# A change to a kernel

A Trainium2 kernel in Tile for eight cores. Each change is traced through the code before it is run; then its result is given, and at the end why.

## The inputs

From the reference program:

~~~python
kernel_name = 'mk_adaln_d2_jaxref_r8_e6a54d'
~~~

The reference program's inputs, by name, type and shape, before any split over the cores:

~~~text
L0_attn_x: bfloat16 [8, 512, 128]
L0_attn_W_qkv: bfloat16 [128, 384]
L0_attn_b_qkv: bfloat16 [384]
L0_attn_W_out: bfloat16 [128, 128]
L0_attn_b_out: bfloat16 [128]
L0_ffn_gate_w: bfloat16 [8, 128]
L0_ffn_rms_w: bfloat16 [128]
L0_ffn_W1: bfloat16 [8, 352, 128]
L0_ffn_W2: bfloat16 [8, 352, 128]
L0_ffn_W3: bfloat16 [8, 128, 352]
L0_c: bfloat16 [8, 128]
L0_wmod: bfloat16 [128, 768]
L1_attn_Wq: bfloat16 [128, 128]
L1_attn_bq: bfloat16 [128]
L1_attn_Wk: bfloat16 [128, 128]
L1_attn_bk: bfloat16 [128]
L1_attn_Wv: bfloat16 [128, 1024]
L1_attn_bv: bfloat16 [1024]
L1_attn_gamma: bfloat16 [128]
L1_attn_beta: bfloat16 [128]
L1_ffn_w_gate: bfloat16 [352, 128]
L1_ffn_w_up: bfloat16 [352, 128]
L1_ffn_w_down: bfloat16 [128, 352]
L1_c: bfloat16 [8, 128]
L1_wmod: bfloat16 [128, 768]
~~~

## The kernel

This version passes the check below. Parts that the changes do not touch are left out, as marked.

~~~python
import contextlib
import math
import ml_dtypes
import numpy as np
import concourse.bass as bass
from concourse import mybir
BF = mybir.dt.bfloat16
FH = mybir.dt.float16
F32 = mybir.dt.float32
U16 = mybir.dt.uint16
I32 = mybir.dt.int32
ALU = mybir.AluOpType
ACT = mybir.ActivationFunctionType
AX = mybir.AxisListType
E = mybir.EngineType
# ... lines 16 to 28 left out
        self.free = dict.fromkeys("DTAP", 0.0)
# ... lines 30 to 34 left out
    def add(self, gen, prio=0.0, t=0.0):
        self.chains.append({"g": gen, "prio": prio, "end": t, "base": t, "eng": None, "op": None, "n": len(self.chains), "held": []})
# ... lines 37 to 94 left out
def D(n, x=1, ptr=0):
    return ("D", n / (960.0 * x) + 0.066 + 0.06 * ptr)
def T(n, m=0):
    return ("T", n / 1200.0 + 0.02 + 0.11 * m)
def A(n):
    return ("A", n * 0.000833 + 0.055)
def P(n, ns=2.3):
    return ("P", n * ns / 1000.0 + 0.09)
def par(op):
    return op + (0,)
# ... lines 105 to 111 left out
def _constants():
    ident = np.eye(128)
    pos = np.arange(512)
    sub = (pos % 128) // 16
    rows = np.zeros((19, 512))
    rows[0] = 1.0
    rows[1] = pos - 256
    rows[2] = 1.0
    for b in range(8):
        rows[3 + b] = -512.0 * (sub < b)
        rows[11 + b] = sub == b
    selq = np.zeros((19, 4, 128))
    selk = np.zeros((19, 4, 128))
    for h in range(16):
        slope = 2.0 ** (-0.5 * (h + 1)) * math.sqrt(8.0)
        g, i = divmod(h, 4)
# ... lines 128 to 137 left out
    return ident, rows, np.concatenate([selq.reshape(19, 512), selk.reshape(19, 512)], 1)
class K:
    def __init__(self, tc, ins, outs):
        self.tc, self.nc, self.ins, self.outs = tc, tc.nc, ins, outs
    def load(self):
        nc, ins, cp = self.nc, self.ins, self.cp
        v, gp, sc, sy = nc.vector, nc.gpsimd, nc.scalar, nc.sync
        ident_np, rows_np, sel_np = _constants()
        T = lambda shape, dt, name: cp.tile(shape, dt, name=name)
        self.x = T([128, 4, 128], BF, "x")
        self.c = T([128, 2], BF, "c")
        self.ident = T([128, 128], BF, "ident")
        self.identf = T([128, 128], FH, "identf")
        self.wmod = T([128, 2, 768], BF, "wmod")
        self.wqkv = T([128, 384], BF, "wqkv")
        self.rows = T([128, 512], BF, "rows")
        self.sel = T([128, 2, 4, 4, 32], BF, "sel")
        self.warmt = T([128, 512], BF, "warmt")
        v.memset(self.warmt[:], 0.0)
        v.memset(self.sel[:], 0.0)
        v.memset(self.rows[:], 0.0)
        warm = T([128, 1], F32, "warm")
        v.memset(warm[:], 0.0)
        sc.activation(warm[:], warm[:], ACT.Tanh)
        self.wgu = T([128, 2, 3, 128], BF, "wgu")
        self.wdn = T([128, 384], BF, "wdn")
        gp.memset(self.wgu[:, :, 2, :], 0.0)
# ... lines 165 to 170 stand in the diff
        gp.memset(self.sel1[:], 0.0)
        self.wqk0 = T([128, 2, 4, 4, 32], BF, "wqk0")
        v.memset(self.wqk0[:], 0.0)
        self.v0 = T([128, 4, 16, 9], FH, "v0")
        v.memset(self.v0[:], 1.0)
        ps = self.psM.tile([128, 512], F32, name="psM")
        for _ in range(9):
            nc.tensor.matmul(ps[:], lhsT=self.warmt[:, 0:128], rhs=self.warmt[:], start=True, stop=True)
        self.moe_alloc()
        sy.dma_start(out=self.x[:], in_=ins["L0_attn_x"][0].rearrange("(t p) d -> p t d", p=128))
        sc.dma_start(out=self.c[:, 0:1], in_=ins["L0_c"][:, :].flatten().rearrange("(p f) -> p f", f=1))
        sc.dma_start(out=self.wmod[:, 0, :], in_=ins["L0_wmod"][:, :])
        sy.dma_start(out=self.ident[:], in_=nc.inline_tensor(_bf(ident_np), name="c_ident")[:])
        sy.dma_start(out=self.wqkv[:], in_=ins["L0_attn_W_qkv"][:, :])
        sy.dma_start(out=self.sel[0:19].rearrange("p a g i j -> p (a g i j)"), in_=nc.inline_tensor(_bf(sel_np), name="c_sel")[:])
        sy.dma_start(out=self.rows[0:19, :], in_=nc.inline_tensor(_bf(rows_np), name="c_rows")[:])
        bqkv = ins["L0_attn_b_qkv"][:]
        for a in range(2):
            sy.dma_start(
# ... lines 190 to 201 stand in the diff
        sy.dma_start(out=self.wdn[:, 0:352], in_=ins["L1_ffn_w_down"][:, :])
        self.colb = T([128, 4], BF, "colb")
        for n, ap in enumerate((bqkv[256:384], ins["L0_ffn_rms_w"][:], ins["L1_attn_gamma"][:], ins["L1_attn_beta"][:])):
            sy.dma_start(out=self.colb[:, n:n + 1], in_=ap.rearrange("(p f) -> p f", f=1))
        self.cols = T([128, 4], F32, "cols")
        self.scb = T([128, 2], FH, "scb")
        self.bv0, self.rmsw, self.gam, self.bet = (self.cols[:, n:n + 1] for n in range(4))
        self.gw = T([8, 128], BF, "gw")
        sy.dma_start(out=self.gw[:], in_=ins["L0_ffn_gate_w"][:, :])
        self.w1T = T([128, 22, 128], BF, "w1T")
        self.w2T = T([128, 22, 128], BF, "w2T")
        self.w3T = T([128, 22, 128], BF, "w3T")
        self.w3 = T([128, 8, 352], BF, "w3")
        sy.dma_start(out=self.w3[:], in_=ins["L0_ffn_W3"][:, :, :].rearrange("e m n -> m e n"))
        for nm, t in (("L0_ffn_W1", self.w1T), ("L0_ffn_W2", self.w2T)):
            src = ins[nm][:, :, :].rearrange("e n d -> (e n) d")
            sy.dma_start_transpose(out=t[:].rearrange("p (o j) d -> p o (j d)", o=1), in_=src)
        sy.dma_start_transpose(out=self.w3T[:], in_=self.w3[:].rearrange("p e n -> p (e n)"))
        self.wqk1 = T([128, 2, 128], BF, "wqk1")
        sy.dma_start(out=self.wqk1[:, 0, :], in_=ins["L1_attn_Wq"][:, :])
        sy.dma_start(out=self.wqk1[:, 1, :], in_=ins["L1_attn_Wk"][:, :])
        self.wv1 = T([128, 1024], BF, "wv1")
# ... lines 224 to 229 stand in the diff
        v, sc = self.nc.vector, self.nc.scalar
        th = self.wp.tile([128, 1], F32, name="th_c")
        c = self.c[:, l:l + 1]
        yield A(50)
        sc.activation(th[:], c, ACT.Tanh, scale=0.5)
        s2 = self.wp.tile([128, 1], F32, name="s2_c")
        yield D(1)
        v.scalar_tensor_tensor(s2[:], th[:], 1.0, c, op0=ALU.add, op1=ALU.mult)
        yield D(1)
        v.tensor_scalar(self.scb[:, l:l + 1], s2[:], 0.5, None, op0=ALU.mult)
    def modulation(self):
        nc, cp = self.nc, self.cp
        yield "wait", "c0"
        yield from self.silu_c(0)
        yield "set", "scb0"
        yield "wait", "wmod0"
        yield "acq", "M"
        yield T(10)
        ps = self.psM.tile([128, 512], F32, name="psM")
        for j in range(2):
            nc.tensor.matmul(ps[:, j:j + 1], lhsT=self.wmod[:, 0, 128 * j:128 * j + 128], rhs=self.scb[:, 0:1], start=True, stop=True)
        self.sa0 = cp.tile([128, 1], F32, name="sa0")
        self.ca0 = cp.tile([128, 1], F32, name="ca0")
        yield D(1)
        nc.vector.tensor_copy(self.sa0[:], ps[:, 0:1])
        yield par(D(1))
        nc.vector.tensor_scalar(self.ca0[:], ps[:, 1:2], 1.0, None, op0=ALU.add)
        yield "rel", "M"
        yield "set", "mod"
    def modulation_bc(self, l, c0, n, plan):
        nc, cp = self.nc, self.cp
        v, sc = nc.vector, nc.scalar
        yield "acq", "M"
        yield T(128 * n)
        ps = self.psM.tile([128, 512], F32, name="psM")
        nc.tensor.matmul(ps[:, 0:128 * n], lhsT=self.scb[:, l:l + 1].to_broadcast([128, 128]), rhs=self.wmod[:, l, 128 * c0:128 * (c0 + n)], start=True, stop=True)
        raws = []
        for j, (kind, name) in enumerate(plan):
            src = ps[:, 128 * j:128 * j + 128]
            t = cp.tile([128, 128], F32, name=name)
            setattr(self, name, t)
            yield par(A(128)) if j else A(128)
            if kind == "plain":
                sc.copy(t[:], src)
            elif kind == "plus1":
                sc.activation(t[:], src, ACT.Identity, bias=1.0)
            else:
                raw = self.wp.tile([128, 128], F32, name="gate_r")
                sc.activation(raw[:], src, ACT.Identity, scale=2.0)
                raws.append((raw, t))
        yield "rel", "M"
        for raw, t in raws:
            sg = self.wp.tile([128, 128], F32, name="gate_s")
            yield D(128, 2)
            v.tensor_scalar(sg[:], raw[:], 0.0, -0.5, op0=ALU.is_ge, op1=ALU.add)
            m = self.wp.tile([128, 128], F32, name="gate_m")
            yield par(D(128))
            v.scalar_tensor_tensor(m[:], raw[:], -1.0, raw[:], op0=ALU.mult, op1=ALU.max)
            yield D(128)
            v.scalar_tensor_tensor(t[:], m[:], 0.5, sg[:], op0=ALU.max, op1=ALU.mult)
    def modulation_bc0(self):
        yield "wait", "scb0", "wmod0", "wout"
        yield from self.modulation_bc(0, 2, 4, [("gate", "ga0"), ("plain", "sb0"), ("plus1", "cb0"), ("gate", "gb0")])
        gp, cp = self.nc.gpsimd, self.cp
# ... lines 294 to 304 stand in the diff
        yield from self.silu_c(1)
        yield from self.modulation_bc(1, 0, 4, [("plain", "sa1"), ("plus1", "ca1"), ("gate", "ga1"), ("plain", "sb1")])
        yield from self.modulation_bc(1, 4, 2, [("plus1", "cb1"), ("gate", "gb1")])
        yield "set", "bc1"
    def rstd(self, dst, var, eps, scale=None):
        gp = self.nc.gpsimd
        n = var.shape[-1]
        yield P(20)
        gp.tensor_scalar(dst, var, 1.0 if scale is None else scale, eps, op0=ALU.mult, op1=ALU.add)
        yield ("P", 0.35 + 0.16 * n)
        gp.tensor_tensor(dst, dst, self.mhalf[:, 0:n], op=ALU.pow)
    def stats(self, src, nt, name):
# ... lines 317 to 319 left out
        for t in range(nt):
            yield par(D(128)) if t else D(128)
            v.bn_stats(st[:, t, :], src[:, t, :])
        for t in range(nt):
            yield par(D(8)) if t else D(8)
# ... lines 325 to 327 left out
    def normalize(self, dst, src, mv, rs, nt):
        for t in range(nt):
            yield par(D(128, 2, 1)) if t else D(128, 2, 1)
            self.nc.vector.tensor_scalar(dst[:, t, :], src[:, t, :], mv[:, t, 0:1], rs[:, t:t + 1], op0=ALU.subtract, op1=ALU.mult)
    def mod_ln(self, out, src, nt, scale, shift, name, eps=1e-5):
        v = self.nc.vector
        mv, rs = yield from self.stats(src, nt, name)
        yield from self.rstd(rs[:], mv[:, :, 1], eps)
        tmp = self.wp.tile([128, nt, 128], F32, name="mln" + name)
        for t in range(nt):
            yield par(D(128, 1, 1))
            v.scalar_tensor_tensor(tmp[:, t, :], src[:, t, :], mv[:, t, 0:1], scale[:], op0=ALU.subtract, op1=ALU.mult)
        for t in range(nt):
            yield par(D(128, 1, 1)) if t else D(128, 1, 1)
            v.scalar_tensor_tensor(out[:, t, :], tmp[:, t, :], rs[:, t:t + 1], shift[:], op0=ALU.mult, op1=ALU.add)
    def tposes(self, src, nt):
        ps = self.psM.tile([128, 1024], FH, name="psM")
        for t in range(nt):
            self.nc.tensor.transpose(ps[:, 128 * t:128 * t + 128], src[:, t, :], self.identf[:])
        return ps
    def l0_weights(self):
        v = self.nc.vector
        yield "wait", "ident"
        yield D(128, 4)
        v.tensor_copy(self.identf[:], self.ident[:])
        yield "set", "identf"
        yield "wait", "wqkv"
        for a in range(2):
            yield D(128, 4)
            v.tensor_copy(
                self.wqk0[:, a].rearrange("p g i j -> p (g i) j")[:, :, 0:8],
                self.wqkv[:, 128 * a:128 * a + 128].rearrange("p (h j) -> p h j", j=8),
            )
        yield "set", "wqk0"
        yield "wait", "colb"
        yield D(4)
        v.tensor_copy(self.cols[:], self.colb[:])
        yield "set", "cols"
    def l0_alloc(self):
# ... lines 367 to 372 stand in the diff
        v = self.nc.vector
        cs = slice(256 * hf, 256 * hf + 256)
        xs = self.x[:, 2 * hf:2 * hf + 2, :]
        yield "wait", "x"
        mv, rs = yield from self.stats(xs, 2, "a")
        yield from self.rstd(rs[:], mv[:, :, 1], 1e-5)
        n = self.wp.tile([128, 2, 128], FH, name="n0")
        yield from self.normalize(n, xs, mv, rs, 2)
        yield "wait", "identf"
        yield "acq", "M"
        yield T(256)
        ps = self.tposes(n, 2)
        yield "wait", "mod"
        yield D(256, 1, 1)
        v.tensor_scalar(self.hT[:, cs], ps[:, 0:256], self.ca0[:, 0:1], self.sa0[:, 0:1], op0=ALU.mult, op1=ALU.add)
        yield "rel", "M"
        yield "set", "hT%d" % hf
    def l0_qk(self, hf, g):
        nc = self.nc
        cs = slice(256 * hf, 256 * hf + 256)
        yield "wait", "hT%d" % hf, "wqk0", "sel"
        yield "acq", "M"
        yield T(1024)
        pq = self.psM.tile([128, 2, 256], F32, name="psM")
        for a in range(2):
            nc.tensor.matmul(pq[:, a, :], lhsT=self.wqk0[:, a, g].rearrange("p i j -> p (i j)"), rhs=self.hT[:, cs], start=True, stop=False)
            nc.tensor.matmul(pq[:, a, :], lhsT=self.sel[:, a, g].rearrange("p i j -> p (i j)"), rhs=self.rows[:, cs], start=False, stop=True)
        if hf == 0 and g == 0:
            yield A(256)
            nc.scalar.copy(self.qk[g][:, 0, cs], pq[:, 0, :])
            yield par(D(256))
            nc.vector.tensor_copy(self.qk[g][:, 1, cs], pq[:, 1, :])
        else:
            yield D(512)
            nc.vector.tensor_copy(self.qk[g][:, :, cs], pq[:])
        yield "rel", "M"
        yield "set", "qk%d%d" % (hf, g)
    def l0_v(self, hf):
        yield "wait", "hT%d" % hf
        yield "acq", "M"
        yield T(256)
        pv = self.psM.tile([128, 2, 128], F32, name="psM")
        for t in range(2):
            self.nc.tensor.matmul(pv[:, t, :], lhsT=self.hT[:, 256 * hf + 128 * t:256 * hf + 128 * t + 128], rhs=self.wqkv[:, 256:384], start=True, stop=True)
        yield D(256)
        self.nc.vector.tensor_copy(self.v0[:, 2 * hf:2 * hf + 2, :, 0:8], pv[:].rearrange("p t (h j) -> p t h j", j=8))
        yield "rel", "M"
        yield "set", "v0%d" % hf
# ... lines 421 to 427 stand in the diff
        diag = rnd == hf
        n = 384 if diag else 512
        for h in range(hf + 1):
            yield "wait", "qk%d%d" % (h, g)
        yield "acq", "S"
        yield "acq", "P%d" % n
        yield T(2 * n, 2 if diag else 1)
        S = self.psS.tile([128, 2, 512], F32, name="psS")
        for j in range(2):
            p0 = 32 * (i0 + j)
            for b in range(2):
                kt = 2 * rnd + b
                qs = q0 + 128 if (diag and b) else q0
                qn = q0 + 256 - qs
                col = 256 * b
                if diag:
                    te.matmul(S[:, j, col:col + 128], lhsT=qk[p0:p0 + 24, 1, 128 * kt:128 * kt + 128], rhs=qk[p0:p0 + 24, 0, qs:qs + 128], start=True, stop=True)
# ... lines 445 to 453 stand in the diff
            yield "set", "exp%d" % rnd
        if diag:
            db = P_[:].rearrange("p h (b q) -> p h b q", q=128)[:, :, 0:3:2, :]
            yield ("P", 0.58)
            gp.affine_select(out=db, in_=db, pattern=[[0, 2], [0, 2], [1, 128]], compare_op=ALU.is_ge, fill=0.0, base=0, channel_multiplier=-1)
        yield "set", "P%d%d%d" % (hf, pr, rnd)
    def l0_PV(self, hf):
        yield "wait", "v00"
        if hf:
            yield "wait", "v01"
        yield "acq", "O"
        po = self.po0[hf] = self.psO.tile([128, 2, 16, 9], F32, name="psO")
        for pr in range(8):
            ptiles = {}
            for rnd in range(hf + 1):
                yield "wait", "P%d%d%d" % (hf, pr, rnd)
                ptiles[rnd] = self.P0[hf, pr, rnd]
            yield T(200 if hf else 60, 1)
            for j in range(2):
                h = 2 * pr + j
                for t in range(2):
# ... lines 475 to 479 left out
                                    blocks.append((ptiles[rnd], 256, 2 * rnd + 1))
                            else:
                                blocks.append((ptiles[rnd], 256 * b + 128 * t, 2 * rnd + b))
                    for n, (P_, off, kt) in enumerate(blocks):
                        self.nc.tensor.matmul(po[:, t, h, :], lhsT=P_[:, j, off:off + 128], rhs=self.v0[:, kt, h, :], start=n == 0, stop=n == len(blocks) - 1)
            for rnd in range(hf + 1):
                yield "rel", "P%d" % (384 if rnd == hf else 512)
        v, te = self.nc.vector, self.nc.tensor
        ts = slice(2 * hf, 2 * hf + 2)
        yield D(32, 0.16)
        v.reciprocal(self.rinv0[:, ts, :], po[:, :, :, 8])
        att = self.wp.tile([128, 2, 16, 8], FH, name="att0")
# ... lines 492 to 498 stand in the diff
        aT = self.wp.tile([128, 256], FH, name="aT0")
        yield D(256)
        v.tensor_scalar(aT[:], ps[:, 0:256], self.bv0, None, op0=ALU.add)
        yield "rel", "M"
        yield "acq", "M"
        yield T(512)
# ... lines 505 to 515 stand in the diff
        self.w2x = {}
        for e in range(1, 8):
            rt, c = divmod(352 * e, 128)
            if c:
                t = cp.tile([128, 2, 128], BF, name="w2x%d" % e)
                self.nc.gpsimd.memset(t[:], 0.0)
                self.w2x[rt] = (e, t)
        self.yT = cp.tile([128, 512], FH, name="yT")
        self.yTe = cp.tile([128, 8, 512], FH, name="yTe")
        self.xg = cp.tile([128, 4, 128], F32, name="xg")
        self.x2 = cp.tile([128, 4, 128], F32, name="x2")
    def moe_weights(self):
        yield "wait", "gw"
        yield "acq", "M"
        yield T(8)
        ps = self.psM.tile([128, 1024], BF, name="psM")
        self.nc.tensor.transpose(ps[:, 0:8], self.gw[:], self.ident[0:8, 0:8])
        yield D(8)
        self.nc.vector.tensor_copy(self.gwT[:], ps[:, 0:8])
        yield "rel", "M"
        yield "set", "gwT"
        yield "wait", "w2T"
        gp = self.nc.gpsimd
        for e in range(1, 8):
            rt, c = divmod(352 * e, 128)
            if c:
                t = self.w2x[rt][1]
                yield P(64, 1.5)
                gp.tensor_copy(t[:, 0, 0:c], self.w2T[:, rt, 0:c])
                yield P(64, 1.5)
                gp.tensor_copy(t[:, 1, c:128], self.w2T[:, rt, c:128])
        yield "set", "w2x"
    def moe_pre(self, hf):
        nc = self.nc
        v, gp, te = nc.vector, nc.gpsimd, nc.tensor
# ... lines 551 to 555 left out
        yield from self.mod_ln(h2, self.x1[:, ts, :], 2, self.cb0, self.sb0, "b")
        ssq = self.wp.tile([128, 2], F32, name="ssq")
        junk = self.wp.tile(B3, BF, name="junk")
        for t in range(2):
            yield par(D(128)) if t else D(128)
# ... lines 561 to 576 left out
        pl = self.psM.tile([128, 512], F32, name="psM")
# ... lines 578 to 615 left out
    def moe_xg(self, hf):
        gp = self.nc.gpsimd
        ts = slice(2 * hf, 2 * hf + 2)
        yield "wait", "wf%d" % hf
        tmp = self.wp.tile([128, 2, 128], F32, name="xgt")
# ... lines 621 to 625 left out
    def moe_yTe(self, hf, ep):
        v, te = self.nc.vector, self.nc.tensor
# ... lines 628 to 632 left out
        pw = self.psM.tile([128, 2, 256], F32, name="psM")
# ... lines 634 to 640 left out
    def moe_up(self, hf, gi):
        v, sc, te = self.nc.vector, self.nc.scalar, self.nc.tensor
        cs = slice(256 * hf, 256 * hf + 256)
        yield "wait", "yT%d" % hf, "w1T", "w2x", "exp0", "exp1"
# ... lines 645 to 649 left out
        S = self.psS.tile([128, 2, 512], F32, name="psS")
# ... lines 651 to 670 left out
    def moe_down(self, hf):
        v = self.nc.vector
        ts = slice(2 * hf, 2 * hf + 2)
        yield "wait", "hm%d0" % hf, "w3T"
        yield "acq", "O"
        po = self.psO.tile([128, 2, 128], F32, name="psO")
# ... lines 677 to 685 left out
        tmp = self.wp.tile([128, 2, 128], F32, name="x2t")
# ... lines 687 to 695 left out
    def quant(self, src, P_, nb, out, name):
# ... lines 697 to 705 left out
        ri = op.tile([P_, nb], F32, name=name + "ri")
# ... lines 707 to 715 left out
        v.tensor_scalar(e[:], e[:], 1.0, MAGIC, op0=ALU.max, op1=ALU.mult)
        yield P(n, 2)
        g.tensor_tensor(xn[:], e[:], xn[:], op=ALU.add)
        yield P(n, 2)
        g.tensor_tensor(e[:], xn[:], e[:], op=ALU.subtract)
        yield P(n, 1.8)
        g.tensor_tensor(b(out), b(e[:]), s[:].unsqueeze(2).to_broadcast([P_, nb, 16]), op=ALU.mult)
        yield "set", name
    def quant_act(self, src, nb, out, eps, name, last):
        v, wp = self.nc.vector, self.wp
# ... lines 726 to 730 left out
        v.tensor_reduce(am[:], b(src), axis=AX.X, op=ALU.max, apply_absolute_value=True)
        s = wp.tile([128, nb], F32, name=name + "s")
        yield D(nb)
        v.tensor_scalar(s[:], am[:], NUDGE / 6.0, eps, op0=ALU.mult, op1=ALU.max)
        ri = wp.tile([128, nb], F32, name=name + "ri")
        yield D(nb, 0.16)
        v.reciprocal(ri[:], s[:])
        xn = wp.tile([128, n], F32, name=name + "xn")
        yield D(n)
        v.tensor_tensor(b(xn[:]), b(src), ri[:].unsqueeze(2).to_broadcast([128, nb, 16]), op=ALU.mult)
        c = wp.tile([128, n], BF, name=name + "c")
# ... lines 742 to 744 left out
        v.tensor_scalar(c[:], c[:], 1.0, 96.0, op0=ALU.max, op1=ALU.mult)
        r = wp.tile([128, n], BF, name=name + "r")
        yield D(n)
        v.tensor_tensor(r[:], c[:], xn[:], op=ALU.add)
        yield D(n, 2)
        v.tensor_tensor(r[:], r[:], c[:], op=ALU.subtract)
        yield D(n) if last else P(n, 2)
        g.tensor_tensor(b(out), b(r[:]), s[:].unsqueeze(2).to_broadcast([128, nb, 16]), op=ALU.mult)
    def l1_alloc(self):
        cp, gp = self.cp, self.nc.gpsimd
        self.xnT = cp.tile([128, 512], FH, name="xnT")
        self.qT1 = [cp.tile([128, 512], FH, name="qT1_%d" % g) for g in range(2)]
        self.kT1 = [cp.tile([128, 512], FH, name="kT1_%d" % g) for g in range(2)]
# ... lines 758 to 771 stand in the diff
        yield "set", "l1mem"
    def l1_weights(self):
        cp, op = self.cp, self.op
        v, gp = self.nc.vector, self.nc.gpsimd
        yield "wait", "wl1", "identf", "l1mem"
        for a in range(2):
            yield P(128, 1.2)
            gp.tensor_copy(self.wqkp[:, a].rearrange("p g i j -> p (g i) j")[:, :, 0:16], self.wqk1[:, a, :].rearrange("p (h j) -> p h j", j=16))
        self.wvs = cp.tile([128, 128], FH, name="wvs")
        w8 = self.wv1[:].rearrange("p (g k) -> p g k", k=8)
        t4 = op.tile([128, 128, 4], F32, name="wvs4")
        for h in range(4):
            hs = slice(32 * h, 32 * h + 32)
            yield P(128, 2)
            gp.tensor_tensor(t4[:, hs], w8[:, hs, 0:4], w8[:, hs, 4:8], op=ALU.add)
        t2 = op.tile([128, 128, 2], F32, name="wvs2")
        yield P(256)
        gp.tensor_tensor(t2[:], t4[:, :, 0:2], t4[:, :, 2:4], op=ALU.add)
        yield P(128)
        gp.tensor_tensor(self.wvs[:], t2[:, :, 0], t2[:, :, 1], op=ALU.add)
        bvs = op.tile([128, 1], F32, name="bvs")
        yield D(8)
        v.tensor_reduce(bvs[:], self.bv1[:], axis=AX.X, op=ALU.add)
        self.bvr = cp.tile([128, 128], FH, name="bvr")
        yield D(128, 4, 1)
        v.tensor_scalar(self.bvr[:], self.identf[:], bvs[:, 0:1], None, op0=ALU.mult)
        yield "set", "l1w"
    def fp4_weights(self):
        sy, gp, cp = self.nc.sync, self.nc.gpsimd, self.cp
        yield "wait", "qw0", "qw1", "qw2", "bc1"
        yield P(128, 1)
        self.wguT = cp.tile([128, 2, 384], FH, name="wguT")
        sy.dma_start_transpose(out=self.wguT[:].rearrange("p a (j n) -> p (a j) n", n=128), in_=self.wguq[:].rearrange("p j d -> p (j d)"))
        wt = self.op.tile([128, 3, 128], FH, name="wdqT")
        sy.dma_start_transpose(out=wt[:], in_=self.wdq[:])
        hgb = self.op.tile([128, 128], F32, name="hgb")
        gp.tensor_scalar(hgb[:], self.gb1[:], 0.5, None, op0=ALU.mult)
        self.wdT = cp.tile([128, 3, 128], FH, name="wdT")
        yield ("A", 0.0)
        yield ("set", "wT_issued")
        yield ("wait", "wT")
        yield P(384, 2)
        gp.tensor_tensor(self.wdT[:], wt[:], hgb[:].unsqueeze(1).to_broadcast([128, 3, 128]), op=ALU.mult)
        yield "set", "wdT"
    def l1_pre(self, hf):
        nc = self.nc
        v, sc, te = nc.vector, nc.scalar, nc.tensor
# ... lines 819 to 821 left out
        yield "wait", "x2%d" % hf, "bc1"
# ... lines 823 to 830 left out
        ps = self.tposes(nn, 2)
        yield "wait", "cols"
        yield D(256, 1, 2)
        v.tensor_scalar(self.xnT[:, cs], ps[:, 0:256], self.gam, self.bet, op0=ALU.mult, op1=ALU.add)
        yield "rel", "M"
        yield "set", "xnT%d" % hf
    def l1_qk(self, hf, g):
        v, sc, te = self.nc.vector, self.nc.scalar, self.nc.tensor
        cs = slice(256 * hf, 256 * hf + 256)
        yield "wait", "xnT%d" % hf, "l1w"
        yield "acq", "M"
        yield T(1024)
        pq = self.psM.tile([128, 2, 256], F32, name="psM")
        for a in range(2):
            te.matmul(pq[:, a, :], lhsT=self.wqkp[:, a, g].rearrange("p i j -> p (i j)"), rhs=self.xnT[:, cs], start=True, stop=False)
            te.matmul(pq[:, a, :], lhsT=self.sel1[:, a, 4 * g:4 * g + 4, :].rearrange("p i j -> p (i j)"), rhs=self.rows[:, 0:256], start=False, stop=True)
        qv = self.qT1[g][:].rearrange("p (c r) -> p r c", r=64)[:, 32 * hf:32 * hf + 32, :]
        yield D(256)
        v.tensor_copy(qv, pq[:, 0, :].rearrange("p (r c) -> p r c", c=8))
        yield par(A(256))
        sc.copy(self.kT1[g][:, cs], pq[:, 1, :])
        yield "rel", "M"
        yield "set", "lqk%d%d" % (hf, g)
    def l1_v(self, hf):
        te = self.nc.tensor
        yield "wait", "xnT%d" % hf, "l1w"
        yield "acq", "M"
        yield T(512)
        pv = self.psM.tile([128, 2, 128], F32, name="psM")
        for t in range(2):
            te.matmul(pv[:, t, :], lhsT=self.xnT[:, 256 * hf + 128 * t:256 * hf + 128 * t + 128], rhs=self.wvs[:], start=True, stop=False)
            te.matmul(pv[:, t, :], lhsT=self.ones[:], rhs=self.bvr[:], start=False, stop=True)
        yield D(256)
        self.nc.vector.tensor_copy(self.v1[:, 2 * hf:2 * hf + 2, :, 0:16], pv[:].rearrange("p t (h j) -> p t h j", j=16))
        yield "rel", "M"
        yield "set", "lv%d" % hf
    def l1_S(self, pr, kt):
        g, i0 = pr // 2, 2 * (pr % 2)
        yield "wait", "lqk0%d" % g, "lqk1%d" % g
        yield "acq", "S"
        yield "acq", "P1"
        yield T(1024, 1)
        S = self.psS.tile([128, 2, 512], F32, name="psS")
        for j in range(2):
# ... lines 875 to 882 stand in the diff
    def l1_PV(self, pr):
        v, te = self.nc.vector, self.nc.tensor
        yield "wait", "lv0", "lv1"
        for kt in range(4):
            yield "wait", "Q%d%d" % (pr, kt)
        yield "acq", "O"
        yield T(2000, 1)
        po = self.psO.tile([128, 8, 17], F32, name="psO")
        for c in range(8):
            for j in range(2):
                for kt in range(4):
# ... lines 894 to 899 stand in the diff
        rg = self.wp.tile([128, 8, 16], F32, name="rg1")
        yield D(128)
        v.tensor_tensor(rg[:], self.ga1[:].rearrange("p (c k) -> p c k", k=16), ri[:].unsqueeze(2).to_broadcast([128, 8, 16]), op=ALU.mult)
        tmp = self.wp.tile([128, 8, 16], F32, name="x3t")
        yield D(128)
        v.tensor_tensor(tmp[:], po[:, :, 0:16], rg[:], op=ALU.mult)
        yield "rel", "O"
        yield D(128)
        v.tensor_tensor(self.x3[:, pr, :], tmp[:].rearrange("p c k -> p (c k)"), self.x2[:, pr, :], op=ALU.add)
        yield "set", "x3%d" % pr
    def ffn(self, t):
        v, sc, te, nc = self.nc.vector, self.nc.scalar, self.nc.tensor, self.nc
        yield "wait", "x3%d" % t, "wdT"
        h4 = self.wp.tile([128, 1, 128], F32, name="h4")
        yield from self.mod_ln(h4, self.x3[:, t:t + 1, :], 1, self.cb1, self.sb1, "d")
        xq = self.wp.tile([128, 1, 128], FH, name="xq")
        yield from self.quant_act(h4[:, 0, :], 8, xq[:, 0, :], 1e-12, "qx", t >= 2)
        yield "acq", "M"
        yield T(128)
        ps = self.tposes(xq, 1)
        xqT = self.wp.tile([128, 128], FH, name="xqT")
        yield A(128)
        sc.copy(xqT[:], ps[:, 0:128])
        yield "rel", "M"
        yield "acq", "O"
        yield "acq", "O"
        yield T(704)
        pg = self.psO.tile([128, 352], F32, name="psO")
        te.matmul(pg[:], lhsT=xqT[:], rhs=self.wguT[:, 0, 0:352], start=True, stop=True)
        pu = self.psO.tile([128, 352], F32, name="psO")
        te.matmul(pu[:], lhsT=xqT[:], rhs=self.wguT[:, 1, 0:352], start=True, stop=True)
        th = self.wp.tile([128, 352], F32, name="thf")
        yield A(352)
        sc.activation(th[:], pg[:], ACT.Tanh, scale=0.5)
        h = self.wp.tile([128, 352], F32, name="hf")
        yield D(352)
        v.scalar_tensor_tensor(h[:], th[:], 1.0, pg[:], op0=ALU.add, op1=ALU.mult)
        yield "rel", "O"
        yield D(352)
        v.tensor_tensor(h[:], h[:], pu[:], op=ALU.mult)
        yield "rel", "O"
        yield from self.quant_act(h[:], 22, self.hq[t][:, 0:352], 2e-12, "qh", t >= 2)
        yield "acq", "M"
        yield T(384)
        ps = self.psM.tile([128, 1024], FH, name="psM")
        for j in range(3):
            te.transpose(ps[:, 128 * j:128 * j + 128], self.hq[t][:, 128 * j:128 * j + 128], self.identf[:])
        hqT = self.wp.tile([128, 3, 128], FH, name="hqT")
        yield A(384)
        sc.copy(hqT[:], ps[:, 0:384].rearrange("p (j d) -> p j d", d=128))
        yield "rel", "M"
        yield "acq", "M"
        yield T(384)
        pd = self.psM.tile([128, 128], F32, name="psM")
        for j in range(3):
            te.matmul(pd[:], lhsT=hqT[:, j, :], rhs=self.wdT[:, j, :], start=j == 0, stop=j == 2)
        yield D(128)
        v.tensor_tensor(self.yo[t][:], pd[:], self.x3[:, t, :], op=ALU.add)
        yield "rel", "M"
        yield "wait", "cc"
        yield ("P", 0.1)
        cc, every = self.cc, self.every
        inc = cc.remote_dma_broadcast_einops(every[t][:], self.yo[t][:], remote_sem=cc.sems[t], repeat="R p f -> S p R f")
        cc.wait_inc(cc.sems[t], inc, acquire=[every[t][:]])
        nc.sync.dma_start(out=self.outs[0][:, 128 * t:128 * t + 128, :].rearrange("r p d -> p r d"), in_=every[t][:])
    def open_collective(self, stack):
        yield "wait", "wdT"
        yield ("P", 0.05)
        self.cc = stack.enter_context(self.tc.collective(replica_groups=[list(range(8))], shared_outs=[e[:] for e in self.every], sems=4))
        yield "set", "cc"
    def run(self):
        tc, cp_ = self.tc, None
        with (
            tc.sbuf_pool(name="const", bufs=1) as self.cp,
# ... lines 974 to 976 left out
            tc.psum_pool(name="psS", bufs=2) as self.psS,
            tc.psum_pool(name="psO", bufs=2) as self.psO,
            tc.psum_pool(name="psM", bufs=2) as self.psM,
            contextlib.ExitStack() as stack,
        ):
            self.P0, self.po0, self.hm, self.P1, self.wf, self.h2 = ({} for _ in range(6))
            self.yo = [self.cp.tile([128, 128], BF, name="yo%d" % t) for t in range(4)]
            self.every = [self.cp.tile([128, 8, 128], BF, name="every%d" % t) for t in range(4)]
            self.wguq = self.op.tile([128, 6, 128], FH, name="wguq")
            self.wdq = self.op.tile([128, 384], FH, name="wdq")
            stack.enter_context(tc.manual_schedule(engines={E.PE, E.Activation, E.DVE, E.Pool, E.SP}))
            self.l0_alloc()
            self.load()
            self.schedule(stack)
# ... lines 991 to 997 stand in the diff
        s.add(self.l0_weights())
# ... lines 999 to 1004 stand in the diff
                    s.add(self.l0_S(hf, pr, rnd))
                if pr == 0:
# ... lines 1007 to 1012 stand in the diff
                s.add(self.moe_yTe(hf, ep))
        for hf in range(2):
            for gi in range(11):
                s.add(self.moe_up(hf, gi))
            s.add(self.moe_down(hf))
            s.add(self.moe_xg(hf), 1.0)
            s.add(self.l1_pre(hf))
# ... lines 1020 to 1025 stand in the diff
        s.add(self.l1_weights(), 1.5)
        for a in range(2):
            s.add(self.quant(self.wgu[:, a].rearrange("p j d -> p (j d)"), 128, 24, self.wguq[:, 3 * a:3 * a + 3, :].rearrange("p j d -> p (j d)"), "qw%d" % a), 1.5, 9.5)
        s.add(self.quant(self.wdn[:], 128, 24, self.wdq[:], "qw2"), 1.5, 10.0)
        s.add(self.fp4_weights(), 1.0)
        s.add(self.transposed(s), 1.0)
        s.add(self.open_collective(stack))
# ... lines 1033 to 1038 stand in the diff
    def transposed(self, s):
        yield "wait", "wT_issued"
        s.at(s.events["wT_issued"][0] + 4.5, "wT")
def kernel(tc, ins, outs):
    K(tc, ins, outs).run()
~~~

## The check

Each version is built for the chip and then run in the instruction-level simulator with its race detector on. The run must end, and the outputs must be finite and agree with the reference within bounds. A version can fail by a data race, a semaphore race, a deadlock, NaN or inf, wrong values, a read of memory that it has not written, or a refusal by the build. The simulator fills memory that was never written with NaN and refuses most reads of bytes that still belong to an earlier tile. Tile gives a tile its slot at its first write; tiles of one tag take their slots in the order in which the code first writes them, while other ready work may be reordered; a deadlock over slots is found when the kernel is built. The race detector takes semaphore waits and drains, with what follows from them, as order. Queue order serves between TensorE's matmuls and transposes, except in the row-tile case below; on another engine it does not order a compute instruction's write after an earlier compute instruction's read, whatever the distance. It also counts as data races, when nothing orders them, two engines on one PSUM bank and 32-partition quadrant, reads included; two matmuls from different row tiles of one tiling mode into one bank and quadrant; and two Pool instructions in which different Q7 cores both read or both write the same 16 partitions, the cores being counted from each operand's start partition. A wait on an engine's compute instruction covers its earlier compute instructions. Most reads of SBUF or PSUM bytes last written under another tensor's name are refused, padding included.

## Change 1, to the kernel above

~~~diff
--- before.py
+++ after.py
@@ -165,6 +165,8 @@
         gp.memset(self.wdn[:, 352:384], 0.0)
         self.mhalf = T([128, 4], F32, "mhalf")
         gp.memset(self.mhalf[:], -0.5)
+        self.ones = T([128, 128], FH, "ones")
+        gp.memset(self.ones[:], 1.0)
         self.econst = T([128, 4], F32, "econst")
         gp.memset(self.econst[:], math.e)
         self.sel1 = T([128, 2, 8, 32], BF, "sel1")
@@ -190,12 +192,14 @@
                 out=self.sel[2:3, a].rearrange("p g i j -> p (g i) j")[:, :, 0:8],
                 in_=bqkv[128 * a:128 * a + 128].rearrange("(o h j) -> o h j", o=1, j=8),
             )
+        self.bqk = [T([1, 256], BF, "bqk%d" % l) for l in range(2)]
+        sy.dma_start(out=self.bqk[0][:], in_=bqkv[0:256].rearrange("(o n) -> o n", o=1))
         sy.dma_start(out=self.c[:, 1:2], in_=ins["L1_c"][:, :].flatten().rearrange("(p f) -> p f", f=1))
         sy.dma_start(out=self.wmod[:, 1, :], in_=ins["L1_wmod"][:, :])
         self.wout = T([128, 128], BF, "wout")
         sy.dma_start(out=self.wout[:], in_=ins["L0_attn_W_out"][:, :])
-        self.bout = T([1, 128], BF, "bout")
-        sy.dma_start(out=self.bout[:], in_=ins["L0_attn_b_out"][:].rearrange("(o n) -> o n", o=1))
+        self.bout = T([128, 128], BF, "bout")
+        sy.dma_start(out=self.bout[:], in_=ins["L0_attn_b_out"][:].partition_broadcast(128))
         for a, nm in enumerate(("L1_ffn_w_gate", "L1_ffn_w_up")):
             sy.dma_start(out=self.wgu[:, a, 0:2, :], in_=ins[nm][0:256, :].rearrange("(j p) d -> p j d", p=128))
             sy.dma_start(out=self.wgu[0:96, a, 2, :], in_=ins[nm][256:352, :])
@@ -224,6 +228,7 @@
         sy.dma_start(out=self.wv1[:], in_=ins["L1_attn_Wv"][:, :])
         for a, nm in enumerate(("L1_attn_bq", "L1_attn_bk")):
             sy.dma_start(out=self.sel1[0:1, a, :, 0:16], in_=ins[nm][:].rearrange("(o h j) -> o h j", o=1, j=16))
+            sy.dma_start(out=self.bqk[1][:, 128 * a:128 * a + 128], in_=ins[nm][:].rearrange("(o n) -> o n", o=1))
         self.bv1 = T([128, 8], BF, "bv1")
         sy.dma_start(out=self.bv1[:], in_=ins["L1_attn_bv"][:].rearrange("(g k) -> g k", k=8))
     def silu_c(self, l):
@@ -294,11 +299,11 @@
         self.woutg = cp.tile([128, 128], FH, name="woutg")
         yield P(128)
         gp.tensor_tensor(self.woutg[:], self.wout[:], self.ga0[:], op=ALU.mult)
-        self.bor = cp.tile([128, 128], FH, name="bor")
-        yield P(128, 0.5)
-        gp.memset(self.bor[:], 0.0)
+        self.bor = cp.tile([128, 4, 128], FH, name="bor")
         yield P(128)
-        gp.tensor_tensor(self.bor[0:1, :], self.bout[:], self.ga0[0:1, :], op=ALU.mult)
+        gp.tensor_tensor(self.bor[:, 0, :], self.bout[:], self.ga0[:], op=ALU.mult)
+        yield P(384, 1.2)
+        gp.tensor_copy(self.bor[:, 1:4, :], self.bor[:, 0:1, :].to_broadcast([128, 3, 128]))
         yield "set", "bc0"
     def modulation_bc1(self):
         yield "wait", "c1"
@@ -367,6 +372,9 @@
         cp = self.cp
         self.hT = cp.tile([128, 512], FH, name="hT")
         self.qk = [cp.tile([128, 2, 512], FH, name="qk0_%d" % g) for g in range(4)]
+        self.scale = [cp.tile([128, 2], F32, name="scale%d" % l) for l in range(2)]
+        self.ind = [cp.tile([128, 2], FH, name="ind%d" % l) for l in range(2)]
+        self.bad = [cp.tile([1, 1], I32, name="bad%d" % l) for l in range(2)]
         self.rinv0 = cp.tile([128, 4, 16], F32, name="rinv0")
         self.x1 = cp.tile([128, 4, 128], F32, name="x1")
     def l0_ln(self, hf):
@@ -421,7 +429,6 @@
     def l0_S(self, hf, pr, rnd):
         nc = self.nc
         sc, gp, te = nc.scalar, nc.gpsimd, nc.tensor
-        isc = 1.0 / math.sqrt(8.0)
         q0 = 256 * hf
         g, i0 = pr // 2, 2 * (pr % 2)
         qk = self.qk[g]
@@ -445,9 +452,10 @@
                     col, qs, qn = col + 128, qs + 128, qn - 128
                 if qn:
                     te.matmul(S[:, j, col:col + qn], lhsT=qk[p0:p0 + 16, 1, 128 * kt:128 * kt + 128], rhs=qk[p0:p0 + 16, 0, qs:qs + qn], start=True, stop=True)
+        yield "wait", "scale0%d" % hf
         yield A(2 * n)
         P_ = self.pp.tile([128, 2, n], BF, name="P0_%d" % n)
-        sc.activation(P_[:], S[:, :, 0:n], ACT.Exp, scale=isc)
+        sc.activation(P_[:], S[:, :, 0:n], ACT.Exp, scale=self.scale[0][:, hf:hf + 1])
         self.P0[hf, pr, rnd] = P_
         yield "rel", "S"
         if pr == 7 and hf == 1:
@@ -492,7 +500,7 @@
         yield D(256)
         v.tensor_tensor(att[:], po[:, :, :, 0:8], self.rinv0[:, ts, :].unsqueeze(3).to_broadcast([128, 2, 16, 8]), op=ALU.mult)
         yield "rel", "O"
-        yield "wait", "bc0", "cols"
+        yield "wait", "bc0", "cols", "br0"
         yield "acq", "M"
         yield T(256)
         ps = self.tposes(att[:].rearrange("p t h j -> p t (h j)"), 2)
@@ -505,11 +513,136 @@
         px = self.psM.tile([128, 2, 128], F32, name="psM")
         for t in range(2):
             te.matmul(px[:, t, :], lhsT=aT[:, 128 * t:128 * t + 128], rhs=self.woutg[:], start=True, stop=False)
-            te.matmul(px[:, t, :], lhsT=self.rows[:, 0:128], rhs=self.bor[:], start=False, stop=True)
+            te.matmul(px[:, t, :], lhsT=self.identf[:], rhs=self.bor[:, 2 * hf + t, :], start=False, stop=True)
         yield D(256)
         v.tensor_tensor(self.x1[:, ts, :], px[:], self.x[:, ts, :], op=ALU.add)
         yield "rel", "M"
         yield "set", "x1%d" % hf
+    def guard(self, l, hf, hT, w, hd):
+        nc = self.nc
+        v, sc, te = nc.vector, nc.scalar, nc.tensor
+        yield "acq", "M"
+        yield T(1024)
+        pt = self.psM.tile([128, 2, 256], F32, name="psM")
+        for t in range(2):
+            te.matmul(pt[:, t, :], lhsT=hT[:, 256 * hf + 128 * t:256 * hf + 128 * t + 128], rhs=w, start=True, stop=False)
+            te.matmul(pt[:, t, :], lhsT=self.ones[0:1, :], rhs=self.bqk[l][:], start=False, stop=True)
+        sq = self.wp.tile([128, 512], BF, name="gsq")
+        yield A(512)
+        sc.activation(sq[:], pt[:].rearrange("p t n -> p (t n)"), ACT.Square)
+        yield "rel", "M"
+        nrm = self.wp.tile([128, 512 // hd], F32, name="gnrm%d" % l)
+        yield D(512)
+        v.tensor_reduce(nrm[:], sq[:].rearrange("p (h j) -> p h j", j=hd), axis=AX.X, op=ALU.add)
+        m = self.wp.tile([128, 1], F32, name="gmax")
+        yield D(512 // hd)
+        v.tensor_reduce(m[:], nrm[:], axis=AX.X, op=ALU.max)
+        yield D(1)
+        v.tensor_scalar(self.ind[l][:, hf:hf + 1], m[:], 70.0 * math.sqrt(hd), None, op0=ALU.is_gt)
+        yield "acq", "M"
+        yield T(4)
+        cnt = self.psM.tile([128, 1], F32, name="psM")
+        for n in range(hf + 1):
+            te.matmul(cnt[:], lhsT=self.ones[:], rhs=self.ind[l][:, n:n + 1], start=n == 0, stop=n == hf)
+        yield D(1)
+        v.tensor_scalar(self.scale[l][:, hf:hf + 1], cnt[:], 0.5, 1.0 / math.sqrt(hd), op0=ALU.is_lt, op1=ALU.mult)
+        yield "set", "scale%d%d" % (l, hf)
+        if hf:
+            yield D(1)
+            v.tensor_scalar(self.bad[l][:], cnt[0:1, :], 0.5, None, op0=ALU.is_gt)
+            yield "set", "bad%d" % l
+        yield "rel", "M"
+    def guard_l0(self, hf):
+        yield "wait", "hT%d" % hf, "bqk0"
+        yield from self.guard(0, hf, self.hT, self.wqkv[:, 0:256], 8)
+    def guard_l1(self, hf):
+        yield "wait", "xnT%d" % hf, "l1w"
+        yield from self.guard(1, hf, self.xnT, self.wqk1[:].rearrange("p a n -> p (a n)"), 16)
+    def branch(self, l):
+        nc = self.nc
+        yield "wait", "bad%d" % l
+        for g in range(4 if l == 0 else 2):
+            for hf in range(2):
+                yield "wait", ("qk%d%d" if l == 0 else "lqk%d%d") % (hf, g)
+        yield "wait", *(("v00", "v01", "bc0", "cols") if l == 0 else ("lv0", "lv1", "x20", "x21", "bc1"))
+        yield D(1)
+        yield par(A(200))
+        yield par(T(200))
+        yield par(("P", 0.3))
+        yield "acq", "M"
+        self.exps = self.psM.tile([128, 512], F32, name="psM")
+        val = nc.values_load(self.bad[l][0:1, 0:1], engines=[E.PE, E.Activation, E.DVE, E.Pool, E.SP], min_val=0, max_val=1)
+        with self.tc.If(val > 0, preferred_fallthrough_block=False):
+            (self.exact1 if l else self.exact0)()
+        yield "rel", "M"
+        yield "set", "br%d" % l
+    def exact_probs(self, q, k, kT, nk, hd, diag):
+        nc = self.nc
+        isc = 1.0 / math.sqrt(hd)
+        ss = self.wp.tile([128, 512], F32, name="ex_s")
+        for n in range(0, nk, 128):
+            nc.tensor.matmul(self.exps[:, 0:128], lhsT=q, rhs=k[:, n:n + 128], start=True, stop=True)
+            nc.vector.tensor_copy(ss[:, n:n + 128], self.exps[:, 0:128])
+        if diag:
+            db = ss[:, nk - 128:nk]
+            nc.gpsimd.affine_select(out=db, in_=db, pattern=[[-1, 128]], compare_op=ALU.is_ge, fill=-1e30, base=0, channel_multiplier=1)
+        m = self.wp.tile([128, 1], F32, name="ex_m")
+        nc.vector.tensor_reduce(m[:], ss[:, 0:nk], axis=AX.X, op=ALU.max)
+        nc.vector.tensor_scalar(m[:], m[:], -isc, None, op0=ALU.mult)
+        p = self.wp.tile([128, 512], BF, name="ex_p")
+        nc.scalar.activation(p[:, 0:nk], ss[:, 0:nk], ACT.Exp, bias=m[:, 0:1], scale=isc)
+        pt = self.exps[:, 256:512].bitcast(BF)
+        for n in range(nk // 128):
+            nc.tensor.transpose(pt[:, 128 * n:128 * n + 128], p[:, 128 * n:128 * n + 128], self.ident[:])
+        PT = self.wp.tile([128, 4, 128], BF, name="ex_pt")
+        nc.vector.tensor_copy(PT[:, 0:nk // 128, :], pt[:, 0:nk].rearrange("p (n q) -> p n q", q=128))
+        return PT
+    def exact0(self):
+        nc = self.nc
+        v, te = nc.vector, nc.tensor
+        for t in range(4):
+            att = self.wp.tile([128, 16, 8], FH, name="ex_att")
+            for h in range(16):
+                g, i = divmod(h, 4)
+                qk, nk = self.qk[g], 128 * (t + 1)
+                PT = self.exact_probs(qk[32 * i:32 * i + 16, 0, 128 * t:128 * t + 128], qk[32 * i:32 * i + 16, 1, 0:nk], None, nk, 8, True)
+                po = self.exps[:, 128:137]
+                for kt in range(t + 1):
+                    te.matmul(po, lhsT=PT[:, kt, :], rhs=self.v0[:, kt, h, :], start=kt == 0, stop=kt == t)
+                ri = self.wp.tile([128, 1], F32, name="ex_ri")
+                v.reciprocal(ri[:], po[:, 8:9])
+                v.tensor_scalar(att[:, h, :], po[:, 0:8], ri[:, 0:1], None, op0=ALU.mult)
+            pa = self.exps[:, 256:320].bitcast(FH)
+            te.transpose(pa, att[:].rearrange("p h j -> p (h j)"), self.identf[:])
+            aT = self.wp.tile([128, 128], FH, name="ex_aT")
+            v.tensor_scalar(aT[:], pa, self.bv0, None, op0=ALU.add)
+            px = self.exps[:, 0:128]
+            te.matmul(px, lhsT=aT[:], rhs=self.woutg[:], start=True, stop=False)
+            te.matmul(px, lhsT=self.identf[:], rhs=self.bor[:, t, :], start=False, stop=True)
+            v.tensor_copy(self.bor[:, t, :], px)
+        v.memset(self.woutg[:], 0.0)
+    def exact1(self):
+        nc = self.nc
+        v, te = nc.vector, nc.tensor
+        for pr in range(4):
+            g, i0 = pr // 2, 2 * (pr % 2)
+            o = self.wp.tile([128, 8, 17], F32, name="ex_o")
+            for j in range(2):
+                p0 = 32 * (i0 + j)
+                for qc in range(4):
+                    PT = self.exact_probs(self.qT1[g][p0:p0 + 32, 128 * qc:128 * qc + 128], self.kT1[g][p0:p0 + 32, :], None, 512, 16, False)
+                    po = self.exps[:, 128:162].rearrange("p (c k) -> p c k", k=17)
+                    for c in range(2):
+                        for kt in range(4):
+                            te.matmul(po[64 * j:64 * j + 64, c, :], lhsT=PT[:, kt, 64 * c:64 * c + 64], rhs=self.v1[:, kt, 2 * pr + j, :], start=kt == 0, stop=kt == 3)
+                    v.tensor_copy(o[64 * j:64 * j + 64, 2 * qc:2 * qc + 2, :], po[64 * j:64 * j + 64])
+            ri = self.wp.tile([128, 8], F32, name="ex_ri1")
+            v.reciprocal(ri[:], o[:, :, 16])
+            tmp = self.wp.tile([128, 8, 16], F32, name="ex_t")
+            v.tensor_tensor(tmp[:], o[:, :, 0:16], ri[:].unsqueeze(2).to_broadcast([128, 8, 16]), op=ALU.mult)
+            v.tensor_tensor(tmp[:], tmp[:], self.ga1[:].rearrange("p (c k) -> p c k", k=16), op=ALU.mult)
+            v.tensor_tensor(self.x2[:, pr, :], tmp[:].rearrange("p c k -> p (c k)"), self.x2[:, pr, :], op=ALU.add)
+        v.memset(self.ga1[:], 0.0)
     def moe_alloc(self):
         cp = self.cp
         self.gwT = cp.tile([128, 8], BF, name="gwT")
@@ -758,14 +891,11 @@
         self.x3 = cp.tile([128, 4, 128], F32, name="x3")
         self.wqkp = cp.tile([128, 2, 2, 4, 32], BF, name="wqkp")
         self.v1 = cp.tile([128, 4, 8, 17], FH, name="v1")
-        self.ones = cp.tile([128, 128], FH, name="ones")
         self.hq = [cp.tile([128, 384], FH, name="hq%d" % t) for t in range(4)]
         yield P(128, 3)
         gp.memset(self.wqkp[:], 0.0)
         yield P(128, 3)
         gp.memset(self.v1[:], 1.0)
-        yield P(128, 0.5)
-        gp.memset(self.ones[:], 1.0)
         for t in range(4):
             yield P(1)
             gp.memset(self.hq[t][:, 352:384], 0.0)
@@ -875,8 +1005,9 @@
             p0 = 32 * (i0 + j)
             self.nc.tensor.matmul(S[:, j, :], lhsT=self.kT1[g][p0:p0 + 32, 128 * kt:128 * kt + 128], rhs=self.qT1[g][p0:p0 + 32, :], start=True, stop=True)
         P_ = self.pp.tile([128, 2, 512], BF, name="P1", bufs=8)
+        yield "wait", "scale11"
         yield A(1024)
-        self.nc.scalar.activation(P_[:], S[:], ACT.Exp, scale=0.25)
+        self.nc.scalar.activation(P_[:], S[:], ACT.Exp, scale=self.scale[1][:, 1:2])
         yield "rel", "S"
         self.P1[pr, kt] = P_
         yield "set", "Q%d%d" % (pr, kt)
@@ -894,6 +1025,7 @@
                     te.matmul(po[64 * j:64 * j + 64, c, :], lhsT=self.P1[pr, kt][:, j, 64 * c:64 * c + 64], rhs=self.v1[:, kt, 2 * pr + j, :], start=kt == 0, stop=kt == 3)
         for kt in range(4):
             yield "rel", "P1"
+        yield "wait", "br1"
         ri = self.wp.tile([128, 8], F32, name="ri1")
         yield D(30)
         v.reciprocal(ri[:], po[:, :, 16])
@@ -991,7 +1123,7 @@
     def schedule(self, stack):
         s = Sched({"M": 2, "O": 2, "S": 2, "P384": 4, "P512": 4, "H": 4, "P1": 8})
         s.free.update(D=2.2, P=2.2, T=4.0, A=2.0)
-        for t, names in ((2.5, "x"), (3.1, "ident"), (2.4, "c0"), (3.6, "wmod0"), (3.7, "wqkv"), (6.0, "sel"), (6.2, "c1"), (7.6, "wout"), (12.0, "colb"), (12.4, "gw"), (8.5, "wg0"), (9.5, "wg1"), (10.0, "wd"), (18.0, "w1T"), (20.5, "w2T"), (23.0, "w3T"), (25.0, "wl1")):
+        for t, names in ((2.5, "x"), (3.1, "ident"), (2.4, "c0"), (3.6, "wmod0"), (3.7, "wqkv"), (6.0, "sel"), (6.1, "bqk0"), (6.2, "c1"), (7.6, "wout"), (12.0, "colb"), (12.4, "gw"), (8.5, "wg0"), (9.5, "wg1"), (10.0, "wd"), (18.0, "w1T"), (20.5, "w2T"), (23.0, "w3T"), (25.0, "wl1")):
             s.at(t, names)
         s.add(self.l0_ln(0))
         s.add(self.modulation())
@@ -999,6 +1131,8 @@
         s.add(self.l0_ln(1), 0.5)
         for hf in range(2):
             for pr in range(8):
+                if pr == 0:
+                    s.add(self.guard_l0(hf), 0.1)
                 if pr % 2 == 0:
                     s.add(self.l0_qk(hf, pr // 2), 0.2)
                 for rnd in range(hf, -1, -1):
@@ -1007,6 +1141,8 @@
                     s.add(self.l0_v(hf), 0.3)
             if hf == 0:
                 s.add(self.modulation_bc0(), 1.0)
+            else:
+                s.add(self.branch(0))
             s.add(self.l0_PV(hf))
             s.add(self.moe_pre(hf))
             for ep in range(4):
@@ -1020,6 +1156,7 @@
             for g in range(2):
                 s.add(self.l1_qk(hf, g))
             s.add(self.l1_v(hf))
+            s.add(self.guard_l1(hf))
         s.add(self.l1_alloc(), 1.0)
         s.add(self.moe_weights(), 1.0)
         s.add(self.modulation_bc1(), 1.5)
@@ -1033,6 +1170,8 @@
         for pr in range(4):
             for kt in range(4):
                 s.add(self.l1_S(pr, kt))
+            if pr == 0:
+                s.add(self.branch(1))
             s.add(self.l1_PV(pr))
             s.add(self.ffn(pr))
         s.run()
~~~

### Trace

1. Diff hunks in order.
 - `load`: `ones` [128,128] FH moves here with its Pool memset. Tiles `bqk0`/`bqk1` [1,256] BF and their DMAs are new. `bout` becomes [128,128], filled by a partition broadcast.
 - `modulation_bc0`: `bor` becomes [128,4,128] and its memset goes.
 - `l0_alloc`: `scale`, `ind` and `bad` per layer.
 - `l0_S`: exp waits for `scale0%d` and takes a [128,1] scale.
 - `l0_PV`: waits for `br0`; the bias matmul uses `identf` and `bor[:, 2*hf+t]`.
 - New `guard`, `branch`, `exact_probs`, `exact0`, `exact1`: psM tiles, wp tags `g*` and `ex_*`.
 - `l1_alloc`: `ones` leaves.
 - `l1_S`: waits for `scale11`.
 - `l1_PV`: waits for `br1`.
 - `schedule`: event `bqk0`, chains for guards and branches.

2. `ones`. Its writer is now `gp.memset(self.ones[:], 1.0)` in `load`, traced before `s.run()`. Readers are `guard` and `l1_v`, both generators run later. Removing the block from `l1_alloc` takes no `set` away; `yield "set", "l1mem"` stays. Nothing reads it unwritten.

3. `bqk`. `bqk[0]` gets `bqkv[0:256]`, all 256 columns. `bqk[1]` gets columns 0:128 at a=0 and 128:256 at a=1. Both are full before any generator runs, and Tile adds the semaphores for the DMA-to-matmul dependency.

4. `bout` and `bor`. The DMA source repeats a DRAM row over 128 partitions; a source may repeat. Pool then writes `bor[:, 0, :]` on all partitions from two SBUF operands. `tensor_copy(self.bor[:, 1:4, :], ...)` reads slice 0. Each Q7 core reads what it wrote itself, since every operand starts at partition 0. In `l0_PV`, hf=0 takes slices 0 and 1, hf=1 takes 2 and 3. With `identf` as lhsT, out[token, d] = bor[token, t, d] = bout·ga0, the same bias as before. `identf` is written before it is needed, because `l0_ln` waits for it.

5. `guard`, first trip (l=0, hf=0, t=0). `pt` is 2·256·4 = 2048 bytes, one bank. lhsT `hT[:, 0:128]` FH with rhs `wqkv[:, 0:256]` BF opens at columns 0:256. Then K=1 with `ones[0:1, :]` and `bqk[0]` closes it. At t=1 `start=True` clears the bank's bits, but the t=0 group has had its last matmul, and data is kept. Is the K=1 matmul a conflicting row tile? Both K=1 matmuls sit at row 0, and the K=128 ones use the whole array, so there are not two row tiles of one mode. Queue order on TensorE then holds.

6. The rest of `guard`. ACT Square reads PSUM into `gsq` [128,512] BF in SBUF. `tensor_reduce` gives 512/8 = 64 sums in `gnrm0`, F32; for l=1, 32 sums. The output is F32, so there is no low-precision accumulation. `m` is [128,1]; `ind` FH takes 0 or 1. `cnt` is 128 products of ones with `ind` for each of the hf + 1 columns, identical on every partition. `scale` = (cnt<0.5)/sqrt(8) = 0.3536, equal to the deleted `isc`; for l=1, 1/sqrt(16) = 0.25. `bad` takes `cnt[0:1, :]` to I32 in SBUF. The PSUM reads by DVE follow the matmul, and "rel" M comes after the last reader.

7. Can `guard` at hf=1 read `ind[:, 0:1]` before the hf=0 guard writes it? `for n in range(hf + 1)` has matmuls over columns 0 and 1, with no explicit event on the other guard. Both chains wait for `bqk0` at 6.1. The hf=0 chain is added first, waits for hT0 (the `l0_ln(0)` chain has the better position), and has the same sequence of operations at equal priority. It gets M first and stays ahead on ACT and DVE. For l=1 xnT0 similarly comes from the earlier chain. The Sched picking code is left out, so this is not closed outright, only likely.

8. Does waiting for scale create a cycle in resources? `l0_S` holds S and P while waiting for `scale0%d`. `guard` needs only M, and M holders (`l0_qk`, `l0_v`, `l0_ln`) wait on `mod` or nothing that needs S. In `l0_ln`, M is held waiting for `mod`, and `modulation` needs the second M; `guard(0)` cannot start before hT0, hence after `mod`. No cycle shows. `l1_S` holds S and P1 waiting for `scale11`, which needs xnT1 and `l1w` only.

9. `br0`. `l0_PV(0)` releases O and P384 before `yield "wait", "bc0", "cols", "br0"`. `branch(0)` waits for bad0, the eight qk events, v00, v01, bc0, cols; none of these comes from `l0_PV` or S. It then takes M and runs to `rel` with no wait inside. The `att0` tile is now live across the branch; `l0_PV(1)` writes its own `att0` perhaps before the first is read. With one buffer this could be a slot cycle. The wp buffer count is on left-out lines; `l0_PV(1)` also needs eight pairs of hf=1 tiles, so the hf=0 chain usually passes br0 earlier.

10. `br1`. `l1_PV` holds O while waiting. `branch(1)` needs x20 and x21 from `moe_down`, which acquires O. But `l1_PV` gets past `Q%d%d` only after `lqk1%d`, so after xnT1 and x21; `moe_down` has finished. It closes.

11. The conditional block. `self.exps` gets its first write inside the If, in the same generator step as `acq M`, so code order of psM tiles and M count agree. `values_load` reads `bad`, written before `bad%d` is set. After `open_collective` the If of layer 1 may lie within the collective; no printed line forbids it and the Trainium skill does not say. Broadcasts come only after x3, hence after br1.

12. Legality inside `exact_probs`. q and k start at 32*i with 16 partitions, or 32 for L1. Successive row tiles into `exps[:, 0:128]` have a DVE copy between them, so each write waits. `pt` is 256 fp32 words seen as 512 BF columns, and the transposes take BF in and BF out. `affine_select` runs on SBUF `ss`. `pa` is 64 words = 128 FH. `po[64*j:64*j+64]` starts at column tile 0 or 64. DVE readers of `po` and the next matmul share a bank at disjoint columns; the bank tracking serializes them.

13. Values if the block runs: exact0 leaves `bor[:, t]` = the whole projected output and `woutg` = 0; `scale` is 0, so the fast path's exps are 1 and finite. exact1 adds to `x2` and zeroes `ga1`, so `x3 = 0 + x2`. The threshold bounds max|q||k|/sqrt(hd) by 70, and exp(70) is finite in fp32 and BF. Ordinary drawn inputs should not pass it, though the drawing function is not printed.

14. Space. `bor` adds 768 bytes, `bqk` 1 KiB, and the wp tags about 7 KiB per buffer. The total cannot be formed from the printed lines, and no near-limit sign shows.

15. Weighing. No certain fault was found. Open risks rank as the `ind` order between guards, `att0` slots over `br0`, and builder limits on the If. The riskiest new access is `exps` first written within the If, closed by `yield "acq", "M"` right before it in one step. The forecast is a pass.

Verdict before the run: it passes the check (chance of passing: 73 in 100).

### Result

The version passed the check.

## Why change 1 passed

A near version deadlocked:

~~~text
concourse.bass_interp.DeadlockException: Deadlock detected!
Tile psS_580 (needed by I-578, BassTileConditionalBlock from kernel.py::573) is waiting for a slot of tag 'psS' (without tag= or offset=, a tile's tag is its name) of pool 'psS' (bufs=2); only 1 of that tag's slots is held (by psS_549), but this control-flow block can't start until as many are free as its body uses.
If the tiles on a line above must be live at the same time, raise bufs= for their tag or give some of them another tag.
Core 0, ins I-2153, InstActivation from kernel.py::458 deadlocked waiting for instruction I-578, BassTileConditionalBlock from kernel.py::573 to start in instruction I-2153
[cut]
~~~

From that version to this one (the hunks that bear on the fault; 3 others are left out):

~~~diff
--- before.py
+++ after.py
@@ -570,15 +570,18 @@
         yield par(T(200))
         yield par(("P", 0.3))
+        yield "acq", "M"
+        self.exps = self.psM.tile([128, 512], F32, name="psM")
         val = nc.values_load(self.bad[l][0:1, 0:1], engines=[E.PE, E.Activation, E.DVE, E.Pool, E.SP], min_val=0, max_val=1)
-        with self.tc.If(val > 0):
+        with self.tc.If(val > 0, preferred_fallthrough_block=False):
             (self.exact1 if l else self.exact0)()
+        yield "rel", "M"
         yield "set", "br%d" % l
     def exact_probs(self, q, k, kT, nk, hd, diag):
         nc = self.nc
         isc = 1.0 / math.sqrt(hd)
-        S = self.psS.tile([128, 2, 512], F32, name="psS")
-        nc.tensor.matmul(S[:, 0, 0:nk], lhsT=q, rhs=k, start=True, stop=True)
         ss = self.wp.tile([128, 512], F32, name="ex_s")
-        nc.vector.tensor_copy(ss[:, 0:nk], S[:, 0, 0:nk])
+        for n in range(0, nk, 128):
+            nc.tensor.matmul(self.exps[:, 0:128], lhsT=q, rhs=k[:, n:n + 128], start=True, stop=True)
+            nc.vector.tensor_copy(ss[:, n:n + 128], self.exps[:, 0:128])
         if diag:
             db = ss[:, nk - 128:nk]
~~~

The change could most easily have broken at the conditional block's demand for slots. The rule comes from the near version's message: a control-flow block "can't start until as many are free as its body uses".

In the near version `exact_probs` wrote `S = self.psS.tile(...)` inside the If. `l0_S` writes its own `psS` tile by matmul and frees it only with the later `sc.activation(P_[:], S[:, :, 0:n], ACT.Exp, ...)`. The scheduler placed the block between the two: `psS_549` was held, and I-2153, an InstActivation at the line where the printed code has that exp, waited for I-578. One of the two `psS` slots was free, but the block wanted both: its body makes a new `psS` tile at every call of `exact_probs`. That the exp is the reader of `psS_549` is likely; the message does not name the pair.

The passing version gives the body no `psS` tile. Its scores go through `self.exps`, a single `psM` tile that also serves every other PSUM use in the block. `yield "acq", "M"` stands before the If and `yield "rel", "M"` after it, with no wait between. `M` has 2 units and `psM` 2 slots, so at most one other `psM` tile is live in the scheduler's plan, and one slot can be free for the block, whose body uses only one. A half-finished `l0_S` then withholds nothing that the block needs.

On a chip. No chip run of this version is shown, and a pass in the simulator leaves that open.

The trace in hindsight. The forecast was right. Steps 11 and 15 decided it: they named `exps`, first written in the If, and `yield "acq", "M"` as its protection. They did not state that a block needs its body's slots before it starts, nor that a `psS` tile would clash with `l0_S`.

Step 13 is false in "`scale` is 0, so the fast path's exps are 1": if only the hf=1 guard trips, `scale[0][:, 0:1]` counts `ind` column 0 alone and stays 1/sqrt(8) = 0.3536.

Steps 7 and 9 rested on left-out lines (the picking code, the `wp` buffer count). The pass settles the `ind` order and the `att0` slots for this schedule, and that the If builds. Whether a taken branch gives right values is not run as far as printed.

To carry over. When a change adds a conditional block to a hand-scheduled kernel, list the pool tags first written in its body, and check that as many slots of each tag as the body uses stay free when tiles of that tag still await a reader ordered behind the block.
